# A change to a kernel

A Trainium2 kernel in raw Bass. Each change is traced through the code before it is run; then its result is given, and at the end why.

## The inputs

The reference program's inputs, by name, type and shape:

~~~text
L0_attn_u: float32 [8, 512, 128]
L0_attn_dt: float32 [64]
L0_attn_A: float32 [64]
L0_attn_Bmat: float32 [128, 64]
L0_attn_C: float32 [64, 128]
L0_attn_D: float32 [128]
L0_attn_norm_w: float32 [128]
L0_ffn_w_red: float32 [128, 16]
L0_ffn_wg: float32 [8, 16]
L0_ffn_W1: float32 [8, 128, 256]
L0_ffn_b1: float32 [8, 256]
L0_ffn_W2: float32 [8, 256, 128]
L0_ffn_b2: float32 [8, 128]
L0_c: float32 [8, 128]
L0_wmod: float32 [128, 768]
L1_attn_Wq: float32 [1024, 128]
L1_attn_Wk: float32 [1024, 128]
L1_attn_Wv: float32 [1024, 128]
L1_attn_Wlr: float32 [32, 128]
L1_attn_Wbeta: float32 [32, 128]
L1_attn_Wo: float32 [128, 1024]
L1_attn_W_in_init: float32 [1, 64, 16, 64]
L1_attn_W_out_init: float32 [1, 64, 16, 64]
L1_ffn_Wg: float32 [128, 8]
L1_ffn_W1: float32 [8, 128, 512]
L1_ffn_b1: float32 [8, 512]
L1_ffn_W2: float32 [8, 512, 128]
L1_ffn_b2: float32 [8, 128]
L1_c: float32 [8, 128]
L1_wmod: float32 [128, 768]
~~~

## The kernel

This version passes the check below. Parts that the changes do not touch are left out, as marked.

~~~python
from contextlib import ExitStack
import concourse.bass as bass
from concourse import mybir
ALU = mybir.AluOpType
ACT = mybir.ActivationFunctionType
AX_X = mybir.AxisListType.X
F32 = mybir.dt.float32
BF16 = mybir.dt.bfloat16
I32 = mybir.dt.int32
ds = bass.ds
P = 128
B, L, C = 8, 512, 128
BP = B // 2
CH = 64
NC = L // CH
T = BP * NC
TU = T - BP
W8 = NC * C
S = 64
E = 8
F0 = 256
F1 = 512
CAP = 256
H, D = 16, 64
HP = H // 2
HD = H * D
# ... lines 27 to 32 stand in the diff
SA, CA, GA, SB, CB, GB = range(6)
class Chain:
    def __init__(self, eng, sem):
        self.eng, self.sem, self.base, self.k = eng, sem, 0, 0
    def link(self, ins):
        ins.then_inc(self.sem, 1)
        self.k += 1
        self.eng.wait_ge(self.sem, self.base + self.k)
    def enter(self, i, per):
        self.outer, self.per = self.base + self.k, per
        self.base, self.k = self.outer + i * per, 0
    def step(self):
        assert self.k == self.per, (self.k, self.per)
        self.base, self.k = self.outer, 0
    def leave(self, n):
        if self.k:
            self.step()
        self.base = self.outer + n * self.per
def program(nc, A):
    ctx = ExitStack()
    with ctx:
        def sb(name, shape, dt=F32):
            return ctx.enter_context(nc.sbuf_tensor(name, shape, dt))
        def sem(name):
            return ctx.enter_context(nc.semaphore(name))
        x_sb = sb("x_sb", [P, T * C])
        mod = [sb(f"mod{l}", [P, BP * 6 * C]) for l in range(2)]
        ident = sb("ident", [P, P])
# ... lines 61 to 66 left out
        before, before_own, all_ones, own_ones = (masks[:, n * P:(n + 1) * P] for n in range(4))
# ... lines 68 to 72 left out
        def view(at, n, dt=F32):
            v = arena[:, at:at + n]
            return v if dt is F32 else v.bitcast(dt)
# ... lines 76 to 81 left out
        ps = [psum[:, 1024 * i:1024 * (i + 1)] for i in (0, 2, 1, 3)]
# ... lines 83 to 86 left out
        rms, ups = ([view(7168 + 1024 * k + L * u, L) for u in range(2)] for k in range(2))
        stats = view(9216, 6 * T)
        xs = [view(9472 + 1024 * u, W8) for u in range(2)]
        a_bc = view(11520, L)
        spread = view(12032, 3 * T)
        states = [view(19712 + L * u, L) for u in range(2)]
# ... lines 93 to 102 left out
        n_cmp = view(21632, 320)
        tile_hot = view(21952, T * 40)
        w_gate, wg_n, wg_s, wg_t, wred_t = view(23232, E), view(23240, 16), view(23256, 16), view(23272, E), view(23280, C)
        r_hot = view(0, T * P // 2, BF16)
        t_rhs = view(2048, T * 80 // 2, BF16)
        gx = [view(4096 + 512 * u, GRP * C) for u in range(2)]
        xg = view(5120, GRP * C)
        hb = view(5632, GRP * F0)
        hgT = view(6656, GRP * F0)
        o_st = [view(7680 + 512 * u, GRP * C) for u in range(2)]
        route = sb("route", [P, 1024])
        mx, m2, slot_f, tile_f, row_f, score, e_sum, n_tiles, t_end, t_start = (route[:, 32 * n:32 * n + 32] for n in range(10))
        wk, pos, e_of, keep = (route[:, 320 + 64 * n:384 + 64 * n] for n in range(4))
        id_f = route[:, 576:656]
        ids_i = route[:, 656:696].bitcast(I32)
        t_exp_i = route[:, 696:736].bitcast(I32)
# ... lines 119 to 125 stand in the diff
        lg1, sh1, pr1 = view(15488, 256), view(15744, 256), view(16000, 256)
        oh1 = view(16256, 512)
        ohb1 = view(16768, 256, BF16)
        run1 = view(17024, 512)
        rk1, scr1 = view(17536, 512), view(18048, 512)
        own_t, both_t, off1 = view(18560, 64), view(18624, 64), view(18688, 64)
        rhs1 = view(18752, 1024, BF16)
# ... lines 133 to 143 stand in the diff
        group_stats, group_mv, group_rstd, group_bias = (small[:, a:b] for a, b in ((0, 24), (24, 32), (32, 36), (36, 40)))
        qk = [view(2048 * u, 2048) for u in range(2)]
        th = [view(4096 + 1024 * u, 1024) for u in range(2)]
        vT = [view(6144 + 1024 * u, 1024) for u in range(2)]
        v_tok = [view(8192 + 1024 * u, 1024) for u in range(2)]
        p_tok, k_tok, g_tok = view(10240, 1024), view(11264, 1024), view(12288, 1024)
        oT, w_outT = view(13312, 1024), view(14336, 1024)
        zs_at, eye_at = 15360, 23488
        zs = [view(zs_at + 2048 * u, 2048) for u in range(2)]
        wd, lr = view(19456, 1024), view(20480, 1024)
        eye = view(eye_at, D)
        back = [view(21504 + 512 * u, BP * C) for u in range(2)]
        group_x, t_tok = view(22528, BP * C), view(23040, BP * 64)
        own_f, w_lb = view(23296, P), view(23424, 64)
        w_in = [view(23552 + 2048 * bp, 1024) for bp in range(BP)]
        w_out = [view(24576 + 2048 * bp, 1024) for bp in range(BP)]
# ... lines 160 to 163 left out
        phase_end, passed = sem("phase_end"), sem("passed")
        x_in = [sem(f"x_in{bp}") for bp in range(BP)]
        c_in, dt_in, a0_in = sem("c_in"), sem("dt_in"), sem("a0_in")
        wm_in = [sem(f"wm_in{l}") for l in range(2)]
        fr_measured, fr_var, fr_std, fr_rates, fr_normed, fr_normed_too, fr_turned, fr_hT = (
            [sem(f"fr_{n}{k}") for k in range(2)] for n in ("measured", "var", "std", "rates", "normed", "normed_too", "turned", "hT"))
        fr_back, fr_rows = sem("fr_back"), sem("fr_rows")
        consts_made, dve_step, pool_step = sem("consts_made"), sem("dve_step"), sem("pool_step")
        cond_tanh, cond_spread = sem("cond_tanh"), sem("cond_spread")
        mod_mm, mod_out, cols_set = sem("mod_mm"), sem("mod_out"), sem("cols_set")
        ln_scaled, h_ready = sem("ln_scaled"), sem("h_ready")
        a0_exp, a0_par, a0_sq, a0_up, a0_rms, a0_rec, a0_scaled, a0_scan, a0_spread, a0_y, a0_gates, a0_shifted, a0_added = (
            sem("a0_" + n) for n in ("exp", "par", "sq", "up", "rms", "rec", "scaled", "scan", "spread", "y", "gates", "shifted", "added"))
        a1_w, wlb_in = sem("a1_w"), sem("wlb_in")
        group_taken, group_measured, group_var, group_std, group_rated, group_normed, group_turned, group_hT, group_tok, group_tanh, group_summed, group_rates = (
            sem("group_" + n) for n in ("taken", "measured", "var", "std", "rated", "normed", "turned", "hT", "tok", "tanh", "summed", "rates"))
        own_set = sem("own_set")
        pe_z, pe_a, pe_vt, pe_kt, pe_pv, pe_pq, pe_pk, pe_pt, pe_ow, pe_wt, pe_gout, pe_y, pe_gin = (
            sem("pe_" + n) for n in ("z", "a", "vt", "kt", "pv", "pq", "pk", "pt", "ow", "wt", "gout", "y", "gin"))
        w_set, eye_set = sem("w_set"), sem("eye_set")
        z_maxed, z_added, pa_done, s_done, am_done = (sem(n) for n in ("z_maxed", "z_added", "pa_done", "s_done", "am_done"))
        z_centered, z_summed, pk_norm, pq_norm, silu_q, silu_k, g_done, wout_new, y_scaled, win_new = (
            sem(n) for n in ("z_centered", "z_summed", "pk_norm", "pq_norm", "silu_q", "silu_k", "g_done", "wout_new", "y_scaled", "win_new"))
        z_exp, vT_out, tanh_q, tanh_k, vtok_out, ktok_out, ptok_out, oT_out, woutT_out = (
            sem(n) for n in ("z_exp", "vT_out", "tanh_q", "tanh_k", "vtok_out", "ktok_out", "ptok_out", "oT_out", "woutT_out"))
        v_scaled, k_scaled, wout_dec, win_dec, x_added = (sem(n) for n in ("v_scaled", "k_scaled", "wout_dec", "win_dec", "x_added"))
        h_stored = [sem(f"h_stored{u}") for u in range(2)]
# ... lines 191 to 199 stand in the diff
        x_turned, xg_ready, h_mm, hb_ready, hg_ready, hg_turned, hgT_ready, o_mm, o_ready = (
            sem("ex_" + n) for n in ("x_turned", "xg_ready", "h_mm", "hb_ready", "hg_ready", "hg_turned", "hgT_ready", "o_mm", "o_ready"))
        o_stored = [sem(f"o_stored{u}") for u in range(2)]
        back_in = [sem(f"back_in{u}") for u in range(2)]
        hot_made = sem("hot_made")
        out_sem = sem("out_sem")
        block = ctx.enter_context(nc.Block())
        def tiles(ap, i, n=NC):
            return ap[:, ds(i * (n * C), n * C)].rearrange("p (t c) -> p t c", c=C)
        def mod_of(l, bp, j):
            return mod[l][:, ds(bp * (6 * C) + j * C, C)]
        def over_tiles(ap, n=NC):
            return ap.unsqueeze(1).to_broadcast([P, n, C])
        def finish(eng, n):
            eng.drain().then_inc(phase_end, 1)
            eng.wait_ge(phase_end, 5 * n)
        def after(eng, sem, n):
            if n > 0:
                eng.wait_ge(sem, n)
# ... lines 219 to 222 left out
        def apart(eng):
            eng.sem_inc(passed, 1)
        def experts_of(eng, g):
            four = eng.value_load(t_exp_i[0:1, ds(g, 1)], min_val=0, max_val=E ** GRP - 1)
            return [((four >> (3 * t)) & (E - 1)).with_bounds(min_val=0, max_val=E - 1) for t in range(GRP)]
        @block.sync
        def _(sp):
            col = lambda v: v.rearrange("(a b) -> a b", b=1)
            row = lambda v: v.rearrange("(a b) -> a b", a=1)
            def load_x(bp):
                for be in range(2):
                    sp.dma_start(x_sb[be * CH:(be + 1) * CH, bp * W8:(bp + 1) * W8].rearrange("p (t c) -> p t c", c=C),
                                 A["L0_attn_u"][2 * bp + be].rearrange("(t p) c -> p t c", p=CH)).then_inc(x_in[bp], 16)
            load_x(0)
            for l in range(2):
                sp.dma_start(ct[:, 8 * l:8 * l + 8], A[f"L{l}_cT"]).then_inc(c_in, 16)
            for be in range(2):
                half = slice(be * S, be * S + S)
                sp.dma_start(dt2[half], col(A["L0_attn_dt"])).then_inc(dt_in, 16)
                sp.dma_start(a2[half], col(A["L0_attn_A"])).then_inc(dt_in, 16)
            sp.dma_start(wm[0], A["L0_wmod"]).then_inc(wm_in[0], 16)
            load_x(1)
            sp.dma_start(bmat, A["L0_attn_Bmat"]).then_inc(a0_in, 16)
            sp.dma_start(normw, col(A["L0_attn_norm_w"])).then_inc(a0_in, 16)
            for be in range(2):
                sp.dma_start(cmat[be * S:be * S + S], A["L0_attn_C"]).then_inc(a0_in, 16)
            sp.dma_start(d_bc, row(A["L0_attn_D"]).to_broadcast([P, C])).then_inc(a0_in, 16)
            load_x(2)
            sp.dma_start(wg_s[0:E, :], A["L0_ffn_wg"]).then_inc(gw, 16)
            sp.dma_start(wred_t[0:16, :], A["L0_ffn_w_redT"]).then_inc(gw, 16)
            load_x(3)
            sp.dma_start(wm[1], A["L1_wmod"]).then_inc(wm_in[1], 16)
            sp.dma_start(w1a.rearrange("c (e f) -> c e f", e=E), A["L0_ffn_W1"].rearrange("e c f -> c e f")).then_inc(f0_w, 16)
            sp.dma_start(w2a.rearrange("r (e j c) -> r e j c", e=E, j=2),
                         A["L0_ffn_W2"].rearrange("e (j r) c -> r e j c", r=P)).then_inc(f0_w, 16)
            sp.dma_start(b1a, A["L0_ffn_b1"].rearrange("(a e) f -> a (e f)", a=1).to_broadcast([P, E * F0])).then_inc(f0_w, 16)
            sp.dma_start(b2a, A["L0_ffn_b2"].rearrange("(a e) f -> a (e f)", a=1).to_broadcast([P, E * C])).then_inc(f0_w, 16)
            for n, w in enumerate(("Wq", "Wk", "Wv")):
                sp.dma_start(w_qkv[:, n * HD:(n + 1) * HD], A[f"L1_attn_{w}T"]).then_inc(a1_w, 16)
            wo4 = A["L1_attn_WoT"].rearrange("(j e r d) c -> e r d j c", e=2, r=2, d=D)
# ... lines 263 to 266 left out
            def load_w_in(bp):
                for be in range(2):
                    half = slice(be * 512, be * 512 + 512)
                    for r in range(2):
                        sp.dma_start(w_in[bp][r * D:(r + 1) * D, half].rearrange("d (p c) -> d p c", c=D),
                                     A["W_inT"].rearrange("(p r) d c -> r d p c", r=2)[r]).then_inc(w_set, 16)
            def load_w_out(bp):
                for be in range(2):
                    half = slice(be * 512, be * 512 + 512)
                    for r in range(2):
                        for g in range(2):
                            for q in range(2):
                                sp.dma_start(w_out[bp][q * D:(q + 1) * D, half].rearrange("d (g j r c) -> d g r j c", g=2, r=2, c=D)[:, g, r],
                                             A["W_out"].rearrange("(g j e r) d c -> g e r d j c", g=2, e=2, r=2)[g, q ^ r, r]
# ... lines 281 to 285 left out
            for bp in range(BP):
                sp.wait_ge(fr_rows, bp + 1)
                sp.dma_start(h_dram[0][bp * NC * P:(bp + 1) * NC * P, :].rearrange("(t p) c -> p t c", p=P),
# ... lines 289 to 293 left out
            sp.dma_start(w_lb[:, 0:32], A["L1_attn_WlrT"]).then_inc(wlb_in, 16)
            sp.dma_start(w_lb[:, 32:64], A["L1_rate_cols"]).then_inc(wlb_in, 16)
            load_w_in(3)
            load_w_out(3)
            with sp.Fori(0, TILES0 // GRP // 2) as i:
                for u in range(2):
                    g = i * 2 + u
                    sp.wait_ge(o_ready, g * GRP + GRP + 1)
                    sp.dma_start(o_dram[ds(g * (GRP * P), GRP * P), :].rearrange("(t p) c -> p t c", p=P),
                                 o_st[u].rearrange("p (t c) -> p t c", c=C)).then_inc(o_stored[u], 16)
            for u in range(2):
                sp.wait_ge(o_stored[u], 16 * (TILES0 // GRP // 2) + 16)
            finish(sp, 3)
            sp.wait_ge(x_added, 1)
            for n in range(2 * BP):
                r0 = P + n * NC * P
                sp.dma_start(y_dram[r0:r0 + NC * P, :].rearrange("(t p) c -> p t c", p=P),
                             hT[:, T * P:(T + 1) * P].unsqueeze(1).to_broadcast([P, NC, C])).then_inc(y_zeroed, 16)
            finish(sp, 4)
# ... lines 313 to 322 stand in the diff
                             tiles(xc, bp)).then_inc(h_stored[0], 16)
# ... lines 324 to 334 stand in the diff
                    r0 = P + k * B * L + bp * NC * P
                    sp.dma_start(back1[:, (2 * bp + k) * W8:(2 * bp + k + 1) * W8].rearrange("p (t c) -> p t c", c=C),
                                 y_dram[r0:r0 + NC * P, :].rearrange("(t p) c -> p t c", p=P)).then_inc(y_in[bp], 16)
            for b in range(B):
                bp, be = divmod(b, 2)
                sp.wait_ge(x_final, bp + 1)
                sp.dma_start(A["out"][b].rearrange("(t p) c -> p t c", p=CH),
                             x_sb[be * CH:(be + 1) * CH, bp * W8:(bp + 1) * W8].rearrange("p (t c) -> p t c", c=C)
                             ).then_inc(out_sem, 16)
            finish(sp, 7)
            sp.wait_ge(out_sem, 16 * B)
        @block.gpsimd
        def _(pool):
            chain = Chain(pool, pool_step)
            chain.link(pool.memset(ident[:, :], 0.0))
# ... lines 350 to 353 left out
            chain.link(pool.affine_select(out=ident[:, :], in_=ident[:, :], compare_op=ALU.not_equal, fill=1.0, base=0,
# ... lines 355 to 371 left out
            pool.sem_inc(consts_made, 1)
            for u in range(2):
                chain.link(pool.memset(xs[u], 0.0))
                pool.sem_inc(o_stored[u], 16)
            pool.sem_inc(consts_made, 1)
# ... lines 377 to 385 left out
            def add_shift(l, j):
                with pool.Fori(0, BP) as bp:
                    pool.wait_ge(ln_scaled, bp + 1)
                    pool.tensor_tensor(tiles(xc, bp), tiles(xc, bp), over_tiles(mod_of(l, bp, j)), ALU.add).then_inc(h_ready, 1)
            def rows_of(table, n):
                return bass.IndirectOffsetOnAxis(ap=table[:, n:n + 1], axis=0)
            def gather_back(n):
                c, bp = divmod(n, BP)
                after(pool, group_taken, c - 1)
                apart(pool)
                pool.indirect_dma_start(back[c % 2][:, bp * C:(bp + 1) * C], None, o_dram[:, :], rows_of(slot_i, bp * NC + c),
                                        bounds_check=TILES0 * P - 1, oob_is_err=False).then_inc(back_in[c % 2], 16)
# ... lines 398 to 400 left out
            for g in range(TILES0 // GRP):
                u = g % 2
                pool.wait_ge(x_turned, g + 1)
                apart(pool)
                for t in range(GRP):
                    pool.indirect_dma_start(gx[u][:, t * C:(t + 1) * C], None, h_dram[0][:, :], rows_of(ids_i, g * GRP + t),
                                            bounds_check=B * L - 1, oob_is_err=False).then_inc(gathered[u], 16)
            finish(pool, 3)
            pool.tensor_copy(eye[0:D, :], ident[0:D, 0:D])
            pool.tensor_copy(eye[D:P, :], ident[D:P, D:P]).then_inc(eye_set, 1)
# ... lines 411 to 459 left out
                    decay_out(i)
                if 0 <= i < TU:
                    scale_k(i)
                if 0 <= i + 1 < T:
                    normalise_p(i + 1, 0, pq_norm)
                if 0 <= i < TU:
                    decay_in(i)
                if 0 <= i < TU:
                    make_g(i)
                if 0 <= i + 1 < TU:
                    normalise_p(i + 1, 1, pk_norm)
                if 0 <= i + 1 < TU:
                    scale_v(i + 1)
            finish(pool, 4)
            add_shift(1, SB)
# ... lines 475 to 502 stand in the diff
            with pool.Fori(0, BP) as bp:
                pool.wait_ge(y_sum, bp + 1)
                pool.tensor_tensor(tiles(x_sb, bp), tiles(x_sb, bp), tiles(back1, bp * 2), ALU.add).then_inc(x_final, 1)
            finish(pool, 7)
        @block.scalar
        def _(act):
            act.wait_ge(c_in, 32)
            act.activation(cth, ct, ACT.Tanh, scale=0.5).then_inc(cond_tanh, 1)
            act.wait_ge(dt_in, 64)
            act.activation(dt_terms[:, 0:1], dt2, ACT.Exp, scale=-1.0).then_inc(a0_exp, 1)
            act.wait_ge(a0_par, 1)
            act.activation(decay, dt_terms[:, 3:4], ACT.Exp, scale=-1.0).then_inc(a0_exp, 1)
            act.wait_ge(consts_made, 1)
            def root(k, bp):
                a, b = bp * NC, (bp + 1) * NC
                act.wait_ge(fr_var[k], bp + 1)
                act.activation(rstd[:, a:b], var[:, a:b], ACT.Sqrt, bias=ln_eps, scale=1.0 / C).then_inc(fr_std[k], 1)
            def norm(k, bp):
                act.wait_ge(fr_rates[k], bp + 1)
                after(act, fr_turned[k], bp - 1)
                for t in range(ACT_TILES):
                    n = bp * NC + t
                    last = act.activation(xn[k][bp % 2][:, t * C:(t + 1) * C], x_sb[:, n * C:(n + 1) * C], ACT.Identity,
                                          scale=rstd[:, n:n + 1], bias=sums[:, n:n + 1])
# ... lines 527 to 534 left out
            def first_hT(bp):
                act.wait_ge(cols_set, 1)
                act.wait_ge(fr_turned[0], bp + 1)
                for be in range(2):
                    b = 2 * bp + be
                    last = act.activation(hT[:, bp * W8 + be * L:bp * W8 + (be + 1) * L], ps[bp % 2][:, be * L:(be + 1) * L], ACT.Identity,
                                          scale=mod_cols[0][:, b:b + 1], bias=mod_cols[0][:, B + b:B + b + 1])
                last.then_inc(fr_hT[0], 1)
                after(act, a0_up, bp)
                for be in range(2):
                    b = 2 * bp + be
                    last = act.activation(sq[:, be * L:(be + 1) * L], ps[bp % 2][:, be * L:(be + 1) * L], ACT.Square,
                                          scale=mod_cols[0][:, b:b + 1], bias=mod_cols[0][:, B + b:B + b + 1])
                last.then_inc(a0_sq, 1)
            def rms_root(bp):
                act.wait_ge(a0_up, bp + 1)
                after(act, a0_scaled, bp - 1)
                act.activation(rms[bp % 2], ps[2][:, L:2 * L], ACT.Sqrt, bias=rms_eps, scale=1.0 / C).then_inc(a0_rms, 1)
# ... lines 553 to 561 left out
            def second_hT(bp):
                act.wait_ge(fr_turned[1], bp + 1)
                for be in range(2):
                    b = 2 * bp + be
                    last = act.activation(hT[:, bp * W8:(bp + 1) * W8].rearrange("c (t e n) -> c e t n", e=2, n=CH)[:, be],
                                          ps[0][:, be * L:(be + 1) * L].rearrange("c (t n) -> c t n", n=CH), ACT.Identity,
                                          scale=mod_cols[0][:, 2 * B + b:2 * B + b + 1], bias=mod_cols[0][:, 3 * B + b:3 * B + b + 1])
# ... lines 569 to 625 left out
            def normalise():
                act.wait_ge(fr_var[0], BP + 1)
                act.activation(rstd, var, ACT.Sqrt, bias=ln_eps, scale=1.0 / C).then_inc(fr_std[0], 1)
                act.wait_ge(fr_rates[0], BP + 1)
                with act.Fori(0, BP) as bp:
                    for t in range(ACT_TILES):
                        last = act.activation(xc[:, ds(bp * W8 + t * C, C)], x_sb[:, ds(bp * W8 + t * C, C)], ACT.Identity,
                                              scale=rstd[:, ds(bp * NC + t, 1)], bias=sums[:, ds(bp * NC + t, 1)])
                    last.then_inc(fr_normed[0], 1)
            def out_of_turn():
                with act.Fori(0, 2) as i:
                    for u in range(2):
                        bp = i * 2 + u
                        act.wait_ge(fr_turned[0], bp + (BP + 1))
                        act.activation(hT[:, ds(bp * W8, W8)], ps[u][:, :], ACT.Copy).then_inc(fr_hT[0], 1)
            with act.Fori(0, TILES0 // GRP // 2) as i:
                for u in range(2):
                    act.wait_ge(hb_ready, i * (2 * GRP) + (u + 1) * GRP)
                    act.activation(hb, hb, ACT.Gelu).then_inc(hg_ready, 1)
# ... lines 645 to 647 left out
            def group_root(c):
                act.wait_ge(group_var, c + 1)
                after(act, group_normed, c)
                act.activation(group_rstd, group_mv.rearrange("p (b k) -> p b k", k=2)[:, :, 1], ACT.Sqrt, bias=ln_eps).then_inc(group_std, 1)
            def group_norm(c):
                act.wait_ge(group_rated, c + 1)
                after(act, group_turned, c)
                for bp in range(BP):
                    t = bp * NC + c
                    last = act.activation(group_x[:, bp * C:(bp + 1) * C], x_sb[:, t * C:(t + 1) * C], ACT.Identity,
                                          scale=group_rstd[:, bp:bp + 1], bias=group_bias[:, bp:bp + 1])
                last.then_inc(group_normed, 1)
            def group_hT_out(c):
                act.wait_ge(group_turned, c + 1)
                for b in range(B):
                    bp, be = divmod(b, 2)
                    at = (bp * NC + c) * P + be * CH
                    last = act.activation(hT[:, at:at + CH], ps[1][:, 512 + b * CH:512 + (b + 1) * CH], ACT.Identity,
                                          scale=mod_cols[1][:, b:b + 1], bias=mod_cols[1][:, B + b:B + b + 1])
# ... lines 667 to 735 left out
                if 0 <= i + 1 < TU:
                    k_tanh(i + 1)
                if 0 <= i - 1 < TU:
                    w_outT_out(i - 1)
                if 0 <= i - 1 < T:
                    oT_of(i - 1)
                if 0 <= i - 1 < TU:
                    p_tok_out(i - 1)
                if i % 4 == 2 and i // 4 + 2 < NC:
                    group_root(i // 4 + 2)
                if i % 4 == 3 and i // 4 + 2 < NC:
                    group_norm(i // 4 + 2)
            finish(act, 4)
            normalise()
            out_of_turn()
            act.wait_ge(oh_done, 2)
# ... lines 752 to 766 stand in the diff
                for t in range(NC):
                    at = (2 * bp + 1) * W8 + t * C
                    last = act.activation(back1[:, at:at + C], back1[:, at:at + C], ACT.Copy,
                                          scale=wk[:, T + bp * NC + t:T + bp * NC + t + 1])
                last.then_inc(y_second, 1)
            finish(act, 7)
        @block.vector
        def _(dve):
            chain = Chain(dve, dve_step)
            def measure(k, bp):
                a, b = bp * NC, (bp + 1) * NC
                if k:
                    dve.wait_ge(a0_added, bp + 1)
                else:
                    dve.wait_ge(x_in[bp], 32)
# ... lines 782 to 806 left out
            def scale_up(bp):
# ... lines 808 to 811 left out
                dve.tensor_tensor(ups[bp % 2], ps[2][:, 0:L], rms[bp % 2], ALU.mult).then_inc(a0_scaled, 1)
# ... lines 813 to 817 left out
            def add_d(bp):
                dve.wait_ge(fr_normed[0], bp + 1)
                dve.wait_ge(fr_normed_too[0], bp + 1)
                dve.tensor_tensor(tiles(x_sb, bp), tiles(x_sb, bp), over_tiles(d_gated[bp]), ALU.add).then_inc(a0_shifted, 1)
# ... lines 822 to 829 left out
            for l in range(2):
                dve.tensor_scalar(st[l].rearrange("k (b n) -> k b n", n=CH),
                                  cth[:, 8 * l:8 * l + 8].unsqueeze(2).to_broadcast([P, B, CH]), 0.5, None, ALU.mult
# ... lines 833 to 846 left out
            chain.link(dve.tensor_copy(a_bc, decay.to_broadcast([P, L])))
# ... lines 848 to 854 left out
            dve.sem_inc(a0_gates, 1)
# ... lines 856 to 895 left out
            def logits_out(f, dst):
                dve.wait_ge(lg_mm, f + 1)
                at = 0 if f else L
# ... lines 899 to 940 left out
            g4 = t_exp_f.rearrange("p (g t) -> p t g", t=GRP)
            packed = g4[:, GRP - 1, :]
            for t in range(GRP - 2, -1, -1):
                chain.link(dve.scalar_tensor_tensor(packed, packed, float(E), g4[:, t, :], ALU.mult, ALU.add))
            chain.link(dve.tensor_copy(t_exp_i[:, 0:TILES0 // GRP], packed))
# ... lines 946 to 950 left out
            with dve.Fori(0, T // 8) as i:
                dve.tensor_tensor(r_hot[:, ds(i * (8 * P), 8 * P)].rearrange("p (t s) -> p t s", s=P), over_t(iota_b[:, 0:P], 8),
                                  row_f[:, ds(i * 8, 8)].unsqueeze(2).to_broadcast([P, 8, P]), ALU.is_equal).then_inc(hot_made, 1)
# ... lines 954 to 956 left out
            chain.link(dve.tensor_copy(ids_i, id_f[:, 0:40]))
# ... lines 958 to 967 left out
            def add_bias1(g):
                of = experts_of(dve, g)
                for t, e in enumerate(of):
                    dve.wait_ge(h_mm, g * GRP + (t // 2 * 2 + 2))
                    dve.tensor_tensor(hb[:, t * F0:(t + 1) * F0], ps[1][:, t * F0:(t + 1) * F0], b1a[:, ds(e * F0, F0)],
                                      ALU.add).then_inc(hb_ready, 1)
            def add_bias2(g, u, n):
                of = experts_of(dve, g)
                dve.wait_ge(o_stored[u], n * 16 + 16)
                dve.wait_ge(o_mm, g * GRP + GRP)
                for t, e in enumerate(of):
                    dve.tensor_tensor(o_st[u][:, t * C:(t + 1) * C], ps[3][:, t * C:(t + 1) * C], b2a[:, ds(e * C, C)],
                                      ALU.add).then_inc(o_ready, 1)
            def rows_out(g):
                dve.wait_ge(x_turned, g + 3)
                dve.tensor_copy(xg, ps[0][:, 0:GRP * C]).then_inc(xg_ready, 1)
            last = TILES0 // GRP - 1
            dve.sem_inc(o_ready, 1)
# ... lines 986 to 988 left out
            with dve.Fori(0, (last - 1) // 2) as i:
# ... lines 990 to 1145 left out
            def layer_norm(l, j):
                with dve.Fori(0, BP) as bp:
                    for t in range(NC):
                        last = dve.bn_stats(stats[:, ds(bp * (NC * 6) + t * 6, 6)], x_sb[:, ds(bp * W8 + t * C, C)])
# ... lines 1150 to 1152 left out
                with dve.Fori(0, BP) as bp:
                    chain.enter(bp, 1)
                    for t in range(ACT_TILES, NC):
                        last = dve.tensor_scalar(xc[:, ds(bp * W8 + t * C, C)], x_sb[:, ds(bp * W8 + t * C, C)],
                                                 rstd[:, ds(bp * NC + t, 1)], sums[:, ds(bp * NC + t, 1)], ALU.mult, ALU.add)
                    chain.link(last)
                    dve.wait_ge(fr_normed[0], bp + (BP + 1))
                    dve.tensor_tensor(tiles(xc, bp), tiles(xc, bp), over_tiles(mod_of(l, bp, j)), ALU.mult
# ... lines 1161 to 1226 left out
            with dve.Fori(0, 2 * T // 8) as n:
                dve.tensor_tensor(pos_hot[:, ds(n * (8 * P), 8 * P)].rearrange("p (t s) -> p t s", s=P), over_t(iota_b[:, 0:P], 8),
                                  row1[:, ds(n * 8, 8)].unsqueeze(2).to_broadcast([P, 8, P]), ALU.is_equal).then_inc(hot_made, 1)
            dve.wait_ge(ids_mm, 2)
            id3 = id_f[:, 0:32].rearrange("p (j m) -> p j m", j=2)
            chain.link(dve.tensor_copy(id_f[:, 0:32], ps[0][:, 0:32]))
            chain.link(dve.scalar_tensor_tensor(id3[:, :, 0:E], id3[:, :, 0:E], float(P), id3[:, :, E:2 * E], ALU.mult, ALU.add))
            row3, in3, off3 = id3[:, :, 0:E], id3[:, :, E:2 * E], id_f[:, 32:48].rearrange("p (j e) -> p j e", j=2)
            chain.link(dve.tensor_scalar(off3, row3, 0.0, part_no, ALU.is_equal, ALU.mult))
            chain.link(dve.tensor_tensor(off3, off3, row3, ALU.add))
            chain.link(dve.tensor_copy(ids_i[:, 2 * E:4 * E].rearrange("p (j e) -> p j e", j=2), off3))
            chain.link(dve.tensor_scalar(in3, row3, -float(P), 0.0, ALU.add, ALU.max))
            chain.link(dve.tensor_scalar(off3, in3, float(B * L), -float(B * L), ALU.is_ge, ALU.mult))
            chain.link(dve.tensor_tensor(in3, in3, off3, ALU.add))
            chain.link(dve.tensor_copy(ids_i[:, 0:2 * E].rearrange("p (j e) -> p j e", j=2), in3))
            finish(dve, 5)
# ... lines 1243 to 1263 stand in the diff
                b3 = [back1[:, (2 * bp + k) * W8:(2 * bp + k + 1) * W8].rearrange("p (t c) -> p t c", c=C) for k in range(2)]
                chain.link(dve.tensor_tensor(b3[0], b3[0], wk[:, bp * NC:(bp + 1) * NC].unsqueeze(2).to_broadcast([P, NC, C]),
                                             ALU.mult))
                dve.wait_ge(y_second, bp + 1)
                chain.link(dve.tensor_tensor(b3[0], b3[0], b3[1], ALU.add))
                dve.tensor_tensor(b3[0], b3[0], over_tiles(mod[1][:, (bp * 6 + GB) * C:(bp * 6 + GB + 1) * C]), ALU.mult
                                  ).then_inc(y_sum, 1)
            finish(dve, 7)
        @block.tensor
        def _(pe):
            def rows_half(r):
                return slice(r * CH, r * CH + CH)
            def columns(l):
                pe.wait_ge(wm_in[l], 16)
                pe.wait_ge(cond_spread, l + 1)
                for k, j in enumerate((CA, SA, CB, SB)):
                    mm = pe.matmul(ps[1][:, k * B:(k + 1) * B], wm[l][:, j * C:(j + 1) * C],
# ... lines 1281 to 1287 left out
            def turn_rows(k, bp, out):
                pe.wait_ge(fr_normed[k], bp + 1)
                pe.wait_ge(fr_normed_too[k], bp + 1)
                for t in range(NC):
                    for be in range(2):
                        mm = pe.transpose(out[:, be * L + t * CH:be * L + (t + 1) * CH], xn[k][bp % 2][rows_half(be), t * C:(t + 1) * C],
                                          ident[rows_half(be), rows_half(be)])
                mm.then_inc(fr_turned[k], 1)
            def up_and_squares(bp):
# ... lines 1297 to 1299 left out
                for be in range(2):
                    pe.matmul(ps[2][be * S:(be + 1) * S, 0:L], nb, hT[:, bp * W8 + be * L:bp * W8 + (be + 1) * L], start=True, stop=True)
                for be in range(2):
                    mm = pe.matmul(ps[2][be * S:(be + 1) * S, L:2 * L], ones_f[:, 0:S], sq[:, be * L:(be + 1) * L], start=True, stop=True)
# ... lines 1304 to 1310 left out
            def back_and_gate(bp):
                pe.wait_ge(fr_hT[1], bp + 1)
                for t in range(NC):
                    at = (bp * NC + t) * P
                    for r in range(2):
                        mm = pe.transpose(ps[1][:, r * L + t * CH:r * L + (t + 1) * CH], hT[rows_half(r), at:at + P],
                                          ident[rows_half(r), rows_half(r)])
                mm.then_inc(fr_back, 1)
                for t in range(bp * NC, (bp + 1) * NC):
                    mm = pe.matmul(ps[2][:, L + t * E:L + (t + 1) * E], hT[:, t * P:(t + 1) * P], w_gate, start=True, stop=True)
# ... lines 1321 to 1337 left out
            pe.transpose(ps[3][0:16, 0:E], wg_n[0:E, :], ident[0:E, 0:E]).then_inc(gw, 1)
# ... lines 1339 to 1370 left out
            def turn(bp):
# ... lines 1372 to 1374 left out
                for t in range(NC):
                    mm = pe.transpose(ps[bp % 2][:, t * P:(t + 1) * P], xc[:, bp * W8 + t * C:bp * W8 + (t + 1) * C], ident[:, :])
# ... lines 1377 to 1386 left out
            pe.sem_inc(x_turned, 2)
# ... lines 1388 to 1406 left out
            def turn_x(g, u, n):
                pe.wait_ge(gathered[u], n * (16 * GRP) + 16 * GRP)
                for t in range(GRP):
                    mm = pe.transpose(ps[0][:, t * P:(t + 1) * P], gx[u][:, t * C:(t + 1) * C], ident[:, :])
                mm.then_inc(x_turned, 1)
            def first_product(g):
                of = experts_of(pe, g)
                pe.wait_ge(xg_ready, g + 1)
                for t, e in enumerate(of):
                    pe.matmul(ps[1][:, t * F0:(t + 1) * F0], xg[:, t * P:(t + 1) * P], w1a[:, ds(e * F0, F0)],
                              start=True, stop=True).then_inc(h_mm, 1)
            def turn_hidden(g):
                pe.wait_ge(hg_ready, g + 1)
                for t in range(2 * GRP):
                    mm = pe.transpose(ps[2][:, t * P:(t + 1) * P], hb[:, t * P:(t + 1) * P], ident[:, :])
                mm.then_inc(hg_turned, 1)
            def second_product(g):
                of = experts_of(pe, g)
                pe.wait_ge(hgT_ready, g + 1)
                pe.wait_ge(o_ready, g * GRP + 1)
                for t, e in enumerate(of):
                    for j in range(2):
                        mm = pe.matmul(ps[3][:, t * C:(t + 1) * C], hgT[:, (2 * t + j) * P:(2 * t + j + 1) * P],
                                       w2a[:, ds(e * F0 + j * C, C)], start=(j == 0), stop=(j == 1))
                    mm.then_inc(o_mm, 1)
            last = TILES0 // GRP - 1
# ... lines 1433 to 1436 left out
            with pe.Fori(0, (last - 1) // 2) as i:
# ... lines 1438 to 1447 left out
            def group_turn(c):
                pe.wait_ge(group_normed, c + 1)
                for bp in range(BP):
                    mm = pe.transpose(ps[1][:, 512 + bp * P:512 + (bp + 1) * P], group_x[:, bp * C:(bp + 1) * C], ident[:, :])
# ... lines 1452 to 1657 left out
                    pe.wait_ge(z_centered, 2 * i)
                    last_logits(i)
            finish(pe, 4)
            pe.wait_ge(gw, 55)
            turn_and_gate(wg1)
            pe.wait_ge(rhs_ready, 3)
            pe.matmul(ps[3][:, 0:512], before_own, ohb1, start=True, stop=True)
            pe.matmul(ps[3][:, 512:1024], own_ones, ohb1, start=True, stop=True)
            pe.wait_ge(lg_out, 2)
            pe.matmul(ps[2][:, 0:512], all_ones, ohb1, start=True, stop=True).then_inc(cnt_done, 1)
            pe.wait_ge(rhs_ready, 4)
            for t in range(2 * T):
                if t % 8 == 0:
                    pe.wait_ge(hot_made, T // 8 + t // 8 + 1)
                mm = pe.matmul(ps[0][:, 0:32], pos_hot[:, t * P:(t + 1) * P], rhs1[:, t * 32:(t + 1) * 32],
                               start=(t == 0), stop=(t == 2 * T - 1))
# ... lines 1674 to 1710 stand in the diff
       "L0_ffn_wg", "L0_ffn_W1", "L0_ffn_b1", "L0_ffn_W2", "L0_ffn_b2", "L0_wmod",
       "L1_ffn_Wg", "L1_ffn_W1", "L1_ffn_b1", "L1_ffn_W2", "L1_ffn_b2", "L1_wmod"]
def layouts(inputs):
    import numpy as np
    a = {n: np.ascontiguousarray(inputs[n]) for n in INS}
    t = lambda x, *axes: np.ascontiguousarray(np.transpose(np.asarray(x), axes))
    a["L0_cT"], a["L1_cT"] = t(inputs["L0_c"], 1, 0), t(inputs["L1_c"], 1, 0)
    for n in ("Wq", "Wk", "Wv", "Wlr", "Wbeta", "Wo"):
        a[f"L1_attn_{n}T"] = t(inputs[f"L1_attn_{n}"], 1, 0)
    heads = [[2 * p + x for p in range(HP)] + [H + 4 * (2 * g + j) + 2 * (x ^ r) + r for g in range(2) for j in range(2) for r in range(2)]
             for x in range(2)]
    a["L1_rate_cols"] = np.ascontiguousarray(a["L1_attn_WbetaT"][:, heads[0] + heads[1]])
    w_in, w_out = np.asarray(inputs["L1_attn_W_in_init"])[0], np.asarray(inputs["L1_attn_W_out_init"])[0]
    a["L0_ffn_w_redT"] = t(inputs["L0_ffn_w_red"], 1, 0)
    a["L1_b1_cols"] = t(np.asarray(inputs["L1_ffn_b1"]).reshape(E, F1 // P, P), 2, 0, 1).reshape(P, -1)
    a["W_inT"] = t(w_in, 1, 2, 0)
    a["W_out"] = t(w_out, 1, 0, 2)
    return a
def kernel(**inputs):
# ... lines 1730 to 1734 left out
    A = {n: nc.dram_tensor(f"in_{n}", a.shape, mybir.dt.from_np(a.dtype), kind="ExternalInput").ap()
         for n, a in arrays.items()}
    A["out"] = nc.dram_tensor("out_x", (B, L, C), F32, kind="ExternalOutput").ap()
    program(nc, A)
    r = run_bass_kernel_spmd(nc, [{f"in_{n}": a for n, a in arrays.items()}], core_ids=[0])
    return r.results[0]["out_x"]
~~~

## The check

Each version is built for the chip and then run in the instruction-level simulator with its race detector on. The run must end, and the outputs must be finite and agree with the reference within bounds. A version can fail by a data race, a semaphore race, a deadlock, NaN or inf, wrong values, a read of memory that it has not written, or a refusal by the build. The simulator fills memory that was never written with NaN and refuses most reads of bytes that still belong to an earlier tile. The race detector takes semaphore waits and drains, with what follows from them, as order. Queue order serves between TensorE's matmuls and transposes, except in the row-tile case below; on another engine it does not order a compute instruction's write after an earlier compute instruction's read, whatever the distance. It also counts as data races, when nothing orders them, two engines on one PSUM bank and 32-partition quadrant, reads included; two matmuls from different row tiles of one tiling mode into one bank and quadrant; and two Pool instructions in which different Q7 cores both read or both write the same 16 partitions, the cores being counted from each operand's start partition. A wait on an engine's compute instruction covers its earlier compute instructions. Most reads of SBUF or PSUM bytes last written under another tensor's name are refused, padding included.

## Change 1, to the kernel above

~~~diff
--- before.py
+++ after.py
@@ -27,6 +27,7 @@
 TILES0 = T + E
 GRP = 4
 ACT_TILES = 5
+AHEAD = 6
 FRONT_NORMS = ((0, 0), (0, 1), (0, 2), (0, 3), (1, 0), (1, 1), (1, 2), (1, 3))
 LN_EPS, RMS_EPS = 1e-5, 1e-6
 BASE_LR, BASE_WD = 0.001, 0.9
@@ -119,7 +120,7 @@
         slot_i = route[:, 736:800].bitcast(I32)
         tile_i = route[:, 800:832].bitcast(I32)
         t_exp_f = route[:, 864:904]
-        w1s = [view(12288 + 512 * u, F1) for u in range(2)]
+        w1s = view(24064, E * F1)
         w2s = view(19840, E * F1)
         b1t, b2b = view(14336, E * 4), view(14400, E * C)
         wg1 = view(15424, E)
@@ -133,11 +134,10 @@
         numbers = view(17024, 512, BF16)
         cnt1 = view(19776, 16)
         pos_hot = view(0, T * P, BF16)
-        gx1 = [view(4096 + 256 * u, 2 * C) for u in range(2)]
+        gx1, o1_st = ([view(2048 * k + 256 * e, 2 * C) for e in range(E)] for k in range(2))
         xg1 = view(5120, 2 * C)
         hg1 = [view(5632 + 1024 * u, 4 * 2 * C) for u in range(2)]
         back1 = view(0, 2 * BP * W8)
-        o1_st = [view(7680 + 256 * u, 2 * C) for u in range(2)]
         h_dram = [nc.dram_tensor(f"h_rows{f}", (B * L, C), F32, kind="Internal").ap() for f in range(2)]
         o_dram = nc.dram_tensor("o_rows", (TILES0 * P, C), F32, kind="Internal").ap()
         y_dram = nc.dram_tensor("y_rows", (P + 2 * B * L, C), F32, kind="Internal").ap()
@@ -191,9 +191,8 @@
         lg_mm, lg_out, ex_done, oh_done, cnt_done, rhs_ready, ids_mm, gw = (
             sem(n) for n in ("lg_mm", "lg_out", "ex_done", "oh_done", "cnt_done", "rhs_ready", "ids_mm", "gw"))
         f0_w, f1_b = sem("f0_w"), sem("f1_b")
-        f1_w = [sem(f"f1_w{u}") for u in range(2)]
-        y_zeroed, o1_free, y_sum, y_second, x_final = (
-            sem(n) for n in ("y_zeroed", "o1_free", "y_sum", "y_second", "x_final"))
+        y_zeroed, y_sum, y_second, x_final = (
+            sem(n) for n in ("y_zeroed", "y_sum", "y_second", "x_final"))
         y_scattered = [sem(f"y_scattered{u}") for u in range(2)]
         y_in = [sem(f"y_in{bp}") for bp in range(BP)]
         gathered = [sem(f"gathered{u}") for u in range(2)]
@@ -313,10 +312,7 @@
             sp.dma_start(wg1, A["L1_ffn_Wg"]).then_inc(gw, 16)
             sp.dma_start(b1t, A["L1_b1_cols"]).then_inc(f1_b, 16)
             sp.dma_start(b2b, A["L1_ffn_b2"].rearrange("(a e) f -> a (e f)", a=1).to_broadcast([P, E * C])).then_inc(f1_b, 16)
-            def expert_weights(e, u):
-                sp.dma_start(w1s[u], A["L1_ffn_W1"].rearrange("e c f -> (e c) f")[ds(e * C, C), :]).then_inc(f1_w[u], 16)
-            for u in range(2):
-                expert_weights(u, u)
+            sp.dma_start(w1s.rearrange("c (e f) -> c e f", e=E), A["L1_ffn_W1"].rearrange("e c f -> c e f")).then_inc(f1_b, 16)
             with sp.Fori(0, BP) as bp:
                 sp.wait_ge(h_ready, bp + 1)
                 sp.dma_start(h_dram[1][ds(bp * (NC * P), NC * P), :].rearrange("(t p) c -> p t c", p=P),
@@ -324,11 +320,6 @@
             sp.dma_start(w2s.rearrange("r (e j c) -> r e j c", e=E, j=4),
                          A["L1_ffn_W2"].rearrange("e (j r) c -> r e j c", r=P)).then_inc(f1_b, 16)
             finish(sp, 5)
-            with sp.Fori(1, E // 2) as i:
-                for u in range(2):
-                    e = i * 2 + u
-                    sp.wait_ge(h_mm, e + (TILES0 - 1))
-                    expert_weights(e, u)
             finish(sp, 6)
             for bp in range(BP):
                 for k in range(2):
@@ -475,28 +466,23 @@
             finish(pool, 5)
             pool.wait_ge(h_stored[0], 96)
             def fetch_rows(e):
-                pool.wait_ge(x_turned, e + (TILES0 // GRP + 1))
                 apart(pool)
                 for t in range(2):
-                    pool.indirect_dma_start(gx1[e % 2][:, t * C:(t + 1) * C], None, h_dram[1][:, :], rows_of(ids_i, e + E * t),
+                    pool.indirect_dma_start(gx1[e][:, t * C:(t + 1) * C], None, h_dram[1][:, :], rows_of(ids_i, e + E * t),
                                             bounds_check=B * L - 1, oob_is_err=False).then_inc(gathered[e % 2], 16)
-            def scatter_rows(e, t):
-                pool.indirect_dma_start(y_dram[:, :], rows_of(ids_i, e + (2 * E + E * t)), o1_st[e % 2][:, t * C:(t + 1) * C], None,
-                                        bounds_check=P + 2 * B * L - 1, oob_is_err=False).then_inc(y_scattered[e % 2], 16)
-            for e in range(3):
+            def scatter_rows(e):
+                pool.wait_ge(o_ready, TILES0 + 1 + e + 1)
+                apart(pool)
+                for t in range(2):
+                    pool.indirect_dma_start(y_dram[:, :], rows_of(ids_i, e + (2 * E + E * t)), o1_st[e][:, t * C:(t + 1) * C], None,
+                                            bounds_check=P + 2 * B * L - 1, oob_is_err=False).then_inc(y_scattered[e % 2], 16)
+            for e in range(AHEAD):
                 fetch_rows(e)
-            pool.sem_inc(o1_free, 2)
             pool.wait_ge(y_zeroed, 32 * BP)
             for e in range(E):
-                pool.wait_ge(o_ready, e + (TILES0 + 2))
-                apart(pool)
-                scatter_rows(e, 0)
-                scatter_rows(e, 1)
-                if e:
-                    pool.wait_ge(y_scattered[(e - 1) % 2], (e + 1) // 2 * 32)
-                    pool.sem_inc(o1_free, 1)
-                if e + 3 < E:
-                    fetch_rows(e + 3)
+                scatter_rows(e)
+                if e + AHEAD < E:
+                    fetch_rows(e + AHEAD)
             for u in range(2):
                 pool.wait_ge(y_scattered[u], 16 * E)
             finish(pool, 6)
@@ -752,15 +738,13 @@
             act.activation(pr1, sh1, ACT.Exp).then_inc(ex_done, 1)
             finish(act, 5)
             g0 = TILES0 // GRP
-            act.wait_ge(f1_b, 48)
-            with act.Fori(0, E // 2) as i:
-                for u in range(2):
-                    e = i * 2 + u
-                    act.wait_ge(h_mm, e + (TILES0 + 1))
-                    for j in range(4):
-                        last = act.activation(hg1[u][:, j * 256:(j + 1) * 256], ps[1 + u][:, j * 256:(j + 1) * 256],
-                                              ACT.Gelu_apprx_tanh, bias=b1t[:, ds(e * 4 + j, 1)])
-                    last.then_inc(hg_ready, 1)
+            act.wait_ge(f1_b, 64)
+            for e in range(E):
+                act.wait_ge(h_mm, e + (TILES0 + 1))
+                for j in range(4):
+                    last = act.activation(hg1[e % 2][:, j * 256:(j + 1) * 256], ps[1 + e % 2][:, j * 256:(j + 1) * 256],
+                                          ACT.Gelu_apprx_tanh, bias=b1t[:, e * 4 + j:e * 4 + j + 1])
+                last.then_inc(hg_ready, 1)
             finish(act, 6)
             for bp in range(BP):
                 act.wait_ge(y_in[bp], 32)
@@ -1243,21 +1227,20 @@
             def slot_rows_out(e):
                 dve.wait_ge(x_turned, e + (TILES0 // GRP + 3))
                 dve.tensor_copy(xg1, ps[0][:, 0:2 * C]).then_inc(xg_ready, 1)
-            def results_out(e, u):
-                dve.wait_ge(o1_free, e + 1)
+            def results_out(e):
+                u = e % 2
                 dve.wait_ge(o_mm, e + (TILES0 + 1))
-                dve.tensor_tensor(o1_st[u].rearrange("p (t c) -> p t c", c=C),
+                dve.tensor_tensor(o1_st[e].rearrange("p (t c) -> p t c", c=C),
                                   ps[3][:, u * 512:u * 512 + 2 * C].rearrange("p (t c) -> p t c", c=C),
-                                  over_tiles(b2b[:, ds(e * C, C)], 2), ALU.add).then_inc(o_ready, 1)
-            dve.wait_ge(f1_b, 48)
+                                  over_tiles(b2b[:, e * C:(e + 1) * C], 2), ALU.add).then_inc(o_ready, 1)
+            dve.wait_ge(f1_b, 64)
             slot_rows_out(0)
-            with dve.Fori(0, E // 2 - 1) as i:
-                for e, u in ((i * 2 + 1, 0), (i * 2 + 2, 1)):
-                    slot_rows_out(e)
-                    results_out(e - 1, u)
-            slot_rows_out(E - 1)
-            results_out(E - 2, 0)
-            results_out(E - 1, 1)
+            for e in range(1, E):
+                slot_rows_out(e)
+                if e >= 2:
+                    results_out(e - 2)
+            results_out(E - 2)
+            results_out(E - 1)
             finish(dve, 6)
             for bp in range(BP):
                 dve.wait_ge(y_in[bp], 32)
@@ -1674,37 +1657,38 @@
             mm.then_inc(ids_mm, 1)
             finish(pe, 5)
             g0 = TILES0 // GRP
-            def turn_slots(e, u, n):
-                pe.wait_ge(gathered[u], n * 32 + (16 * TILES0 // 2 + 32))
+            def turn_slots(e):
+                pe.wait_ge(gathered[e % 2], e // 2 * 32 + (16 * TILES0 // 2 + 32))
                 for t in range(2):
-                    mm = pe.transpose(ps[0][:, t * P:(t + 1) * P], gx1[u][:, t * C:(t + 1) * C], ident[:, :])
+                    mm = pe.transpose(ps[0][:, t * P:(t + 1) * P], gx1[e][:, t * C:(t + 1) * C], ident[:, :])
                 mm.then_inc(x_turned, 1)
-            def slots_first(e, u, n):
-                pe.wait_ge(f1_w[u], n * 16 + 16)
+            def slots_first(e):
                 pe.wait_ge(xg_ready, e + (g0 + 1))
                 for j in range(4):
-                    mm = pe.matmul(ps[1 + u][:, j * 256:(j + 1) * 256], w1s[u][:, j * P:(j + 1) * P], xg1, start=True, stop=True)
+                    mm = pe.matmul(ps[1 + e % 2][:, j * 256:(j + 1) * 256], w1s[:, e * F1 + j * P:e * F1 + (j + 1) * P], xg1,
+                                   start=True, stop=True)
                 mm.then_inc(h_mm, 1)
-            def slots_second(e, u):
+            def slots_second(e):
+                u = e % 2
                 pe.wait_ge(hg_ready, e + (g0 + 1))
+                if e >= 2:
+                    pe.wait_ge(o_ready, TILES0 + 1 + e - 1)
                 for t in range(2):
                     for j in range(4):
                         mm = pe.matmul(ps[3][:, u * 512 + t * C:u * 512 + (t + 1) * C],
                                        hg1[u][:, j * 256 + t * P:j * 256 + (t + 1) * P],
-                                       w2s[:, ds(e * F1 + j * C, C)], start=(j == 0), stop=(j == 3))
+                                       w2s[:, e * F1 + j * C:e * F1 + (j + 1) * C], start=(j == 0), stop=(j == 3))
                 mm.then_inc(o_mm, 1)
-            pe.wait_ge(f1_b, 48)
-            turn_slots(0, 0, 0)
-            slots_first(0, 0, 0)
-            with pe.Fori(0, E // 2 - 1) as i:
-                for e, u, n in ((i * 2 + 1, 1, i), (i * 2 + 2, 0, i + 1)):
-                    turn_slots(e, u, n)
-                    slots_first(e, u, n)
-                    slots_second(e - 1, 1 - u)
-            turn_slots(E - 1, 1, E // 2 - 1)
-            slots_first(E - 1, 1, E // 2 - 1)
-            slots_second(E - 2, 0)
-            slots_second(E - 1, 1)
+            pe.wait_ge(f1_b, 64)
+            turn_slots(0)
+            slots_first(0)
+            turn_slots(1)
+            for e in range(1, E):
+                slots_first(e)
+                if e + 1 < E:
+                    turn_slots(e + 1)
+                slots_second(e - 1)
+            slots_second(E - 1)
             finish(pe, 6)
             finish(pe, 7)
 INS = ["L0_attn_u", "L0_attn_dt", "L0_attn_A", "L0_attn_Bmat", "L0_attn_C", "L0_attn_D", "L0_attn_norm_w",
~~~

### Trace

1. Hunks in order.
- `AHEAD = 6` is added.
- `w1s` turns from two 512-column slots at 12288 into one view, 24064..28160.
- `gx1` becomes eight 256-column slots in 0..2048 and `o1_st` eight in 2048..4096.
- The semaphores `f1_w` and `o1_free` go.
- sp: one load of all `W1` onto `f1_b`, and the phase 6 weight loop goes.
- pool: `fetch_rows` loses its `x_turned` wait, six fetches go out first, and `scatter_rows` takes its `o_ready` wait inside and loses the per-expert `y_scattered` wait.
- act: static loop, `f1_b` at 64.
- dve: static loop, `results_out` two experts behind, no `o1_free`.
- pe: static loop, `turn_slots(e + 1)` moved before `slots_second(e - 1)`, and a new `o_ready` wait.

2. Constants: T = 32, E = 8, TILES0 = 40, GRP = 4, g0 = 10, NC = 8, BP = 4. Entering phase 6, `x_turned` is 2 + 10 = 12, `xg_ready` 10, `h_mm` 40, `hg_ready` 10, `o_mm` 40 and `o_ready` 1 + 40 = 41. Each `gathered[u]` has had 5 groups x 4 x 16 = 320, which equals `16 * TILES0 // 2`.

3. Does `w1s` at 24064..28160 land on live bytes? It covers parts of `w_in[0..2]` and `w_out[0..1]`, which belong to phase 4. Its load is issued after `finish(sp, 4)`, and every engine drains before that barrier. The neighbour `w2s` ends at 23936. The arena reaches at least 31744 through `w_out[3]`. The definition of `xc` is left out, but no printed line puts a phase 5 user in that range. `f1_b` receives `b1t`, `b2b`, `w1s` and `w2s`, 64 in all, and every user waits for 64. That wait needs all four complete, so sharing the semaphore does no harm here.

4. Do `gx1` and `o1_st` collide with `pos_hot` (0..4096)? `pos_hot` is read by PE in phase 5, before `finish(pe, 5)`. The fetches follow `finish(pool, 5)`. `back1` (0..8192) is loaded after `finish(sp, 6)`, and pool reaches that barrier only after `y_scattered[u] >= 128`, four experts x 32 each. Space reuse closes on those barriers.

5. PSUM and `xg1` in the new PE order: turn 0, first 0, turn 1; first 1, turn 2, second 0; first 2, turn 3, second 1; and so on to first 7, second 6; second 7. May turn 1 overwrite `ps[0]` while DVE reads it for expert 0? First 0 waits `xg_ready >= 11`, which is that copy, and turn 1 comes after it. May DVE overwrite `xg1` while first 1 reads it? `slot_rows_out(2)` waits `x_turned >= 15`, set by turn 2, behind first 1 on PE. The Trainium skill, on TensorE, states that matmuls start and complete in program order, so this closes. The same holds for expert 7.

6. `ps[1 + e % 2]` and `hg1`: first 2 reuses expert 0's banks. Second 0 stands before it and waits `hg_ready >= 11`, so ACT has read them. ACT writes `hg1[0]` for expert 2 after `h_mm >= 43`, set by first 2, behind second 0. Both close.

7. `ps[3]`: second 2 writes bank half 0, which `results_out(0)` reads. The new wait is `TILES0 + 1 + e - 1` = 42 for e = 2, and `results_out(0)` lifts `o_ready` to 42. For e = 7 it is 47, result 5. The other half is another bank, so DVE and PE may overlap there. The scatter of e waits 42 + e, exactly its own result.

8. Could the two-behind DVE order deadlock? DVE runs slot 0, slot 1, slot 2, result 0, slot 3, result 1, up to slot 7, result 5, 6, 7. First 3 needs slot 3, which stands behind result 0, which needs second 0, already passed. First 7 needs slot 7 behind result 4, which needs second 4, done in the e = 5 trip. Second 7 needs result 5. Fetches 6 and 7 follow scatters 0 and 1, which need only results 0 and 1. There is no cycle.

9. Scatters: more DMAs now write `y_dram` at once. `y_scattered` is awaited only as a final total of 128, which no partial mixture can meet. Each expert has its own `o1_st` slot, so dropping `o1_free` leaves no reuse. Earlier, scatters of two neighbouring experts could already be in flight. The row tables are partly left out, so whether masked slots of different experts share a trash row is not settled here.

10. Fetches: each does two indirect DMAs with `.then_inc(gathered[e % 2], 16)`. The removed line was `pool.wait_ge(x_turned, e + (TILES0 // GRP + 1))`. For e = 2 it demanded 13, that is, turn 0 complete. Turn 0 itself had waited `gathered[0] >= 352`, so fetch 2 could not add to `gathered[0]` before fetch 0 had been counted in full. Distinct slots replace the buffer protection, but what replaces the counting protection?

11. Pool now issues `for e in range(AHEAD): fetch_rows(e)` with nothing between but `apart(pool)`, a `sem_inc` on `passed` that waits for no DMA. So fetches 0, 2 and 4 are in flight on `gathered[0]`, six DMAs with 96 increments; fetches 1, 3 and 5 likewise on `gathered[1]`. `turn_slots(0)` waits `gathered[0] >= 0 // 2 * 32 + 352`, 32 above base. Any 32 of those 96 increments satisfy it.

12. Could one queue make the increments arrive in order? The Trainium skill's DMA page says a DMA's sixteen engines post their increments independently, and that with two DMAs in flight on one semaphore the wait for the first can be met by early completions of the second, leaving stale bytes. It also says that nothing orders DMAs across the sixteen engines. Being on the Pool queue therefore supplies no order.

13. Middle and end: `turn_slots(2)` waits 384 while fetch 4 may be counting, and fetch 6, issued after scatter 0, joins without any wait on fetches 2 or 4 in pool's own order. Scatter 0 follows `results_out(0)`, itself behind PE's turn 2, whose threshold is already ambiguous. Only the final threshold 448 (expert 6) is the semaphore's full total and thus unambiguous. On `gathered[1]` the thresholds for experts 1, 3 and 5 have the same fault.

14. Consequence: the wait in `turn_slots(0)` can be met by increments of different DMAs, and the transpose could then read `gx1[0]` before its rows land. The printed kernel elsewhere keeps one fetch per semaphore outstanding: the phase 3 loop waits `x_turned, g + 1` before refilling slot u.

15. Weighing: barriers, PSUM order, thresholds and the new weight view hold on the printed lines. The fault is the shared count on `gathered[u]`, present as soon as fetch 2 is issued beside fetch 0 and met at PE's first wait in phase 6. The unordered read of `gx1[0]` follows from it and ranks second. The forecast is a semaphore race on `gathered`.

Verdict before the run: it fails with a semaphore race (chance of passing: 10 in 100).

### Result

The version failed with a semaphore race.

~~~text
SemaphoreRace: PE (I-15525) waits for semaphore $233 gathered0 >= 352, which can be met by Pool (I-1253) (incremented it to 336), Pool (I-1256) (incremented it to 352) and also by Pool (I-1281) (incremented it to 400), Pool (I-1284) (incremented it to 416): on hardware the wait may pass after either.
~~~

## Trying a fix

Steps 10 to 13 found it: fetch 0 takes gathered0 from 320 to 336 and 352, fetch 4 to 400 and 416, unordered with PE's wait for 352. Each outstanding fetch needs its own count; the four y_in semaphores, idle until phase 7, supply those missing.

~~~diff
--- before.py
+++ after.py
@@ -197,4 +197,5 @@
         y_in = [sem(f"y_in{bp}") for bp in range(BP)]
         gathered = [sem(f"gathered{u}") for u in range(2)]
+        fetched = gathered + y_in
         x_turned, xg_ready, h_mm, hb_ready, hg_ready, hg_turned, hgT_ready, o_mm, o_ready = (
             sem("ex_" + n) for n in ("x_turned", "xg_ready", "h_mm", "hb_ready", "hg_ready", "hg_turned", "hgT_ready", "o_mm", "o_ready"))
@@ -470,5 +471,5 @@
                 for t in range(2):
                     pool.indirect_dma_start(gx1[e][:, t * C:(t + 1) * C], None, h_dram[1][:, :], rows_of(ids_i, e + E * t),
-                                            bounds_check=B * L - 1, oob_is_err=False).then_inc(gathered[e % 2], 16)
+                                            bounds_check=B * L - 1, oob_is_err=False).then_inc(fetched[e % AHEAD], 16)
             def scatter_rows(e):
                 pool.wait_ge(o_ready, TILES0 + 1 + e + 1)
@@ -748,5 +749,5 @@
             finish(act, 6)
             for bp in range(BP):
-                act.wait_ge(y_in[bp], 32)
+                act.wait_ge(y_in[bp], 64)
                 for t in range(NC):
                     at = (2 * bp + 1) * W8 + t * C
@@ -1244,5 +1245,5 @@
             finish(dve, 6)
             for bp in range(BP):
-                dve.wait_ge(y_in[bp], 32)
+                dve.wait_ge(y_in[bp], 64)
                 b3 = [back1[:, (2 * bp + k) * W8:(2 * bp + k + 1) * W8].rearrange("p (t c) -> p t c", c=C) for k in range(2)]
                 chain.link(dve.tensor_tensor(b3[0], b3[0], wk[:, bp * NC:(bp + 1) * NC].unsqueeze(2).to_broadcast([P, NC, C]),
@@ -1659,5 +1660,6 @@
             g0 = TILES0 // GRP
             def turn_slots(e):
-                pe.wait_ge(gathered[e % 2], e // 2 * 32 + (16 * TILES0 // 2 + 32))
+                base = 16 * TILES0 // 2 if e % AHEAD < 2 else 0
+                pe.wait_ge(fetched[e % AHEAD], base + e // AHEAD * 32 + 32)
                 for t in range(2):
                     mm = pe.transpose(ps[0][:, t * P:(t + 1) * P], gx1[e][:, t * C:(t + 1) * C], ident[:, :])
~~~

Fetches 0 to 5 now count apart. Fetches 6 and 7 reuse gathered0 and gathered1 only after results 0 and 1, hence after turns 0 and 1; their threshold is 384. Each y_in holds 32 before phase 7 adds 32, behind the barrier, so 64 is its full total. No semaphore is added. The remaining risk is a hidden fault: scatters overlapping on shared rows of y_dram, or a left-out user of the w1s range. Both seem less likely than a pass. Chance of passing: 80 in 100.

The patched version stopped with an error in the simulator.

~~~text
RuntimeError: Attempt to update semaphore #229 y_in0 but it's being used by a software dma
~~~

### A second try, on top of the first

The first try named the right fault, but its patch fell short: it fell to an error in the simulator. Pool's fetch 2 puts software DMA increments on `y_in[0]`, and `sp.dma_start` in phase 7 updates that same semaphore, #229, from another kind of queue. The message refuses that update. `y_in[1]` to `y_in[3]` carry the same slip. Each fetch in flight needs a count that only Pool's DMAs raise. `y_scattered` is one such: scatter 0 follows result 0, second product 0 and so turn 2, and scatter 1 likewise follows turn 3, so fetches 2 and 3 can use it, with 32 added to its final total of 128. Scatters may precede turns 4 and 5, so fetches 4 and 5 need two new semaphores.

~~~diff
--- before.py
+++ after.py
@@ -197,5 +197,5 @@
         y_in = [sem(f"y_in{bp}") for bp in range(BP)]
         gathered = [sem(f"gathered{u}") for u in range(2)]
-        fetched = gathered + y_in
+        fetched = gathered + y_scattered + [sem(f"fetched{u}") for u in range(2)]
         x_turned, xg_ready, h_mm, hb_ready, hg_ready, hg_turned, hgT_ready, o_mm, o_ready = (
             sem("ex_" + n) for n in ("x_turned", "xg_ready", "h_mm", "hb_ready", "hg_ready", "hg_turned", "hgT_ready", "o_mm", "o_ready"))
@@ -486,5 +486,5 @@
                     fetch_rows(e + AHEAD)
             for u in range(2):
-                pool.wait_ge(y_scattered[u], 16 * E)
+                pool.wait_ge(y_scattered[u], 16 * E + 32)
             finish(pool, 6)
             with pool.Fori(0, BP) as bp:
@@ -749,5 +749,5 @@
             finish(act, 6)
             for bp in range(BP):
-                act.wait_ge(y_in[bp], 64)
+                act.wait_ge(y_in[bp], 32)
                 for t in range(NC):
                     at = (2 * bp + 1) * W8 + t * C
@@ -1245,5 +1245,5 @@
             finish(dve, 6)
             for bp in range(BP):
-                dve.wait_ge(y_in[bp], 64)
+                dve.wait_ge(y_in[bp], 32)
                 b3 = [back1[:, (2 * bp + k) * W8:(2 * bp + k + 1) * W8].rearrange("p (t c) -> p t c", c=C) for k in range(2)]
                 chain.link(dve.tensor_tensor(b3[0], b3[0], wk[:, bp * NC:(bp + 1) * NC].unsqueeze(2).to_broadcast([P, NC, C]),
~~~

All phase 6 row counts are raised by Pool's DMAs alone, and `y_in` is back to its 32. PE's waits for turns 2 and 3 are 32 and pass before any scatter on the same semaphore; the end waits for 160, the full total. Two semaphores are added where the change removed three, so the supply suffices. What remains is a fault not yet reached, such as scatters meeting in `y_dram` or a left-out user of the `w1s` range; a pass is likelier. Chance of passing: 79 in 100.

The patched version passed the check.

The run confirms separate counts for the overlapping fetches; it was not run on a chip. The patch cures the fault: turns 2 and 3 take their `y_scattered` counts before scatters 0 and 1 are issued, and the end waits for the full 160. Six fetches still go out ahead, and no overlap of the change is given up. The first try's "supply those missing" is false: software DMA increments cannot share `y_in` with `sp.dma_start`. No further printed place needs mending.

## Why change 1 failed

The deciding rule is on the Trainium skill's DMA page: when two DMAs in flight share a semaphore, early engine completions of the later one can fill the count awaited for the earlier. Before the change, the `x_turned` wait held fetch 2 until turn 0 had taken its count. Such increments are harmless when ordered after the wait, or after the increments that the wait counts; those of fetch 4 were ordered after neither. A chip would be exposed to stale rows in `gx1[0]`; that page reports such stale reads on trn2.

The trace in hindsight. The forecast was right, by the true cause. Steps 10 to 12 decided it, and they hold. Step 15's "PE's first wait in phase 6" is right only for waits on `gathered`, since `pe.wait_ge(f1_b, 64)` stands before it.

Recounted: 320, 352, 384 and 448 on `gathered`, 13 on `x_turned`, 42 and 47 on `o_ready` all hold. The stale read that step 14 derives shares this cause, and the patched version closes both.

Step 3 leaned on the left-out definition of `xc`, and step 9 on partly left-out row tables. The patched version keeps the `w1s` placement, the PE and DVE order and the freer scatters, so the check accepts them. Step 9 left the trash row open, but the printed `off3` lines send every slot whose row is 0 to row `part_no`, whatever its expert. If `part_no`, whose definition is left out, is the partition's number, experts share rows below P, and the printed reads of `y_dram` begin at row P.

To carry over. When a change issues DMA prefetches further ahead and drops the wait between them, check the completion semaphore as well as the buffers: separate destination slots do not help if several fetches in flight still count on one semaphore with partial thresholds. A semaphore borrowed for the cure must also suit the kind of DMA that raises it.
